# A change to a kernel

A Trainium2 kernel in Tile for eight cores. Each change is traced through the code before it is run; then its result is given, and at the end why.

## The inputs

From the reference program:

~~~python
kernel_name = 'mk_adj_resnorm_d1_adj_r2_4fba0b'
_drawn_inputs = setup_float32
def setup_float32(seed: int=0):
    np.random.seed(seed)
    _w = jnp.asarray
    def _rec_inputs():
        import jax
        import jax.numpy as jnp
        _gk = jax.random.key(0)
        x = -0.001547 + 1.001 * jax.random.normal(jax.random.fold_in(_gk, 1), (2048, 64), jnp.float32)
        _w = (1.0 + jnp.arange(2048, dtype=jnp.float32)) ** (-0.5)
        _w = _w / _w.mean()
        _pij = jnp.clip(0.000976562 * _w[:, None] * _w[None, :], 0.0, 1.0)
        _a = jax.random.uniform(jax.random.fold_in(_gk, 2), (2048, 2048)) < _pij
        _a = jnp.logical_or(_a, jnp.eye(2048, dtype=bool))
        _af = _a.astype(jnp.float32)
        _af = _af * jax.random.uniform(jax.random.fold_in(_gk, 3), (2048, 2048), jnp.float32, 0.05, 1)
        adj = _af
        return (x, adj)
    x, adj = _rec_inputs()
    def _L0_gnn_setup():
        import jax, jax.numpy as jnp
        import numpy as np
        def _laplacian(A):
            d = jnp.sum(A, axis=-1)
            dinv = 1.0 / jnp.sqrt(d)
            return A * dinv[:, None] * dinv[None, :]
        def _poly(A, theta):
            t = jax.nn.sigmoid(theta)
            N = A.shape[-1]
            P = jnp.eye(N, dtype=A.dtype)
            seg = P
            for i in range(theta.shape[0]):
                seg = seg @ A
                P = P + seg * t[i]
            return P
        key = jax.random.key(0)
        k1, k2, k3, k4 = jax.random.split(key, 4)
        N, DIN, DOUT, K_CHEB = (2048, 64, 64, 2)
        return {'x': jax.random.normal(k1, (N, DIN), dtype=jnp.float32), 'A': jax.random.uniform(k2, (N, N), dtype=jnp.float32), 'theta': jax.random.normal(k3, (K_CHEB,), dtype=jnp.float32), 'W': jax.random.normal(k4, (DOUT, DIN), dtype=jnp.float32) / np.float32(np.sqrt(DIN)), 'b': jnp.zeros((DOUT,), dtype=jnp.float32), 'k': 4}
    _L0_gnn_all = _L0_gnn_setup()
    _L0_gnn_in = {k: v for k, v in _L0_gnn_all.items() if k in ('theta', 'W', 'b')}
    del _L0_gnn_all
    return {'x': x, 'adj': adj, 'L0_gnn_theta': _L0_gnn_in['theta'], 'L0_gnn_W': _L0_gnn_in['W'], 'L0_gnn_b': _L0_gnn_in['b']}
def setup_float32(seed=0):
    import zlib
    import numpy as np
    out = dict(_drawn_inputs(seed))
    spreads = {'L0_gnn_b': (0.0, 0.1)}
    factors = {'L0_gnn_theta': 64.0}
    for name, (base, spread) in spreads.items():
        noise = np.random.default_rng([zlib.crc32(name.encode()), seed]).standard_normal(out[name].shape)
        drawn = base * np.exp(spread * noise) if base else spread * noise
        out[name] = jnp.asarray(drawn.astype(out[name].dtype))
    for name, factor in factors.items():
        out[name] = (out[name] * factor).astype(out[name].dtype)
    return out
def setup_inputs():
    return {k: jnp.asarray(v).astype(jnp.bfloat16) for k, v in setup_float32(0).items()}
~~~

## The kernel

This version passes the check below.

~~~python
import concourse.bass as bass
from concourse import mybir
from concourse.masks import make_identity
F32 = mybir.dt.float32
BF = mybir.dt.bfloat16
U32 = mybir.dt.uint32
I32 = mybir.dt.int32
ALU = mybir.AluOpType
ACTF = mybir.ActivationFunctionType
N, P, KT, D = 2048, 128, 16, 64
DEPTH = 3
def input_shard_spec():
    return {}
def kernel(tc, ins, outs):
    nc = tc.nc
    x, adj = ins["x"], ins["adj"]
    theta, W, b = ins["L0_gnn_theta"], ins["L0_gnn_W"], ins["L0_gnn_b"]
    out = outs[0]
    groups = [list(range(8))]
    pid = nc.partition_id()
    own = pid * 256
    with (
        tc.sbuf_pool(name="sb", bufs=1) as sb,
        tc.psum_pool(name="ps", bufs=1) as ps,
        tc.tile_pool(name="dr", bufs=1, space=bass.MemoryType.DRAM) as dr,
        tc.manual_schedule(engines={mybir.EngineType.PE, mybir.EngineType.DVE, mybir.EngineType.Activation, mybir.EngineType.SP}),
    ):
        def after(dep, on):
            tc.add_manual_dep(
                dep.ins,
                on.ins.name,
                mybir.DependencyInfo(mybir.DependencyClass.Sync, mybir.DependencyReason.DATA),
                reason="bounded load queue",
            )
        aown = sb.tile([P, 2, N], BF, name="aown")
        A = [[sb.tile([P, 4, 512], BF, name=f"A{n}_{g}") for g in range(4)] for n in range(4)]
        av = adj.rearrange("(g k p) c -> g p k c", g=4, p=P)
        def loadA(n, g, eng=None):
            return (eng or nc.sync).dma_start(out=A[n][g][:], in_=av[g][:, :, n * 512 : (n + 1) * 512])
        nc.scalar.preload_act_table(ACTF.Sigmoid)
        th = sb.tile([P, 2], BF, name="th")
        nc.scalar.dma_start(out=th[:], in_=theta[:].unsqueeze(0).broadcast_to([P, 2]))
        xa = sb.tile([P, 4, 4, D], BF, name="xa")
        nc.scalar.dma_start(out=xa[:], in_=x.rearrange("(g p k) d -> p g k d", p=P, k=4))
        for q in range(4):
            iown = nc.sync.dma_start(
                out=aown[:, :, q * 512 : (q + 1) * 512],
                in_=adj[bass.ds(own, 256), q * 512 : (q + 1) * 512].rearrange("(t p) c -> p t c", p=P),
            )
        wsb = sb.tile([D, D], BF, name="wsb")
        nc.scalar.dma_start(out=wsb[:], in_=W[:, :])
        loadA(0, 0)
        loadA(0, 1)
        ident = sb.tile([P, P], BF, name="ident")
        make_identity(nc, ident[:])
        ones = sb.tile([P, 1], BF, name="ones")
        nc.vector.memset(ones[:], 1.0)
        rev = sb.tile([P, N], I32, name="rev")
        nc.gpsimd.iota(rev[:], pattern=[[-1, N]], base=N - 1, channel_multiplier=0)
        t01 = sb.tile([P, 2], F32, name="t01")
        nc.scalar.activation(t01[:], th[:], ACTF.Sigmoid)
        nc.scalar.preload_act_table(ACTF.Sqrt)
        onec = sb.tile([P, 1], F32, name="onec")
        nc.vector.memset(onec[:], 1.0)
        epsc = sb.tile([P, 1], F32, name="epsc")
        nc.vector.memset(epsc[:], 1e-5)
        def rsqrt(dst, src, nm, cols, bias=0.0):
            r = sb.tile([P, cols], F32, name=nm + "_sq")
            nc.scalar.activation(r[:], src, ACTF.Sqrt, bias=bias)
            nc.vector.reciprocal(dst, r[:])
        def hilo(src, cols, nm):
            hl = sb.tile([P, cols, 2], BF, name=nm)
            nc.vector.tensor_copy(hl[:, :, 0], src)
            nc.vector.tensor_sub(hl[:, :, 1], src, hl[:, :, 0])
            return hl
        dall = sb.tile([P, 8, 2], F32, name="dall")
        gall = sb.tile([P, 8, 2], F32, name="gall")
        crow = sb.tile([P, 8, 256], F32, name="crow")
        oall = [sb.tile([P, 8, D], BF, name=f"oall{t}") for t in range(2)]
        with (
            tc.collective(
                replica_groups=groups,
                shared_outs=[dall[:], gall[:], crow[:], oall[0][:], oall[1][:]],
                sems=5,
            ) as cc,
        ):
            AT = [sb.tile([P, 4, 256], BF, name=f"AT{q}") for q in range(4)]
            at = lambda k, t: AT[k // 4][:, k % 4, t * P : (t + 1) * P]
            pd = ps.tile([P, 2], F32, name="pd", tag="sp")
            def dmm(q):
                for t in range(2):
                    for k in range(q * 4, q * 4 + 4):
                        nc.tensor.matmul(
                            pd[:, t : t + 1], at(k, t), ones[:], start=(k == 0 and t == 0), stop=(k == KT - 1), skip_group_check=True
                        )
            for q in range(4):
                for t in range(2):
                    pt = ps.tile([P, 4, P], BF, name=f"pt{q}{t}", tag="acc", bufs=5)
                    for kk in range(4):
                        k = q * 4 + kk
                        nc.tensor.transpose(pt[:, kk, :], aown[:, t, k * P : (k + 1) * P], ident[:])
                    if t == 0:
                        nc.scalar.copy(AT[q][:, :, :P], pt[:])
                    else:
                        nc.vector.tensor_copy(AT[q][:, :, P:], pt[:])
                if q:
                    dmm(q - 1)
            dmm(3)
            down = sb.tile([P, 2], F32, name="down")
            idown = nc.vector.tensor_copy(down[:], pd[:])
            cc.remote_dma_broadcast_einops(dall[:], down[:], remote_sem=cc.sems[0], repeat="R p c -> S p R c")
            cc.wait_inc(cc.sems[0], 16, acquire=[dall[:]])
            dv = dall[:].rearrange("p r t -> p (r t)")
            i02 = loadA(0, 2)
            after(i02, idown)
            chain = [i02, loadA(0, 3)]
            brow = sb.tile([P, D], BF, name="brow")
            nc.sync.dma_start(out=brow[:], in_=b[:].unsqueeze(0).broadcast_to([P, D]))
            xown = sb.tile([P, 2, D], BF, name="xown")
            nc.sync.dma_start(out=xown[:], in_=x[bass.ds(own, 256), :].rearrange("(t p) d -> p t d", p=P))
            rdo = sb.tile([P, 2], F32, name="rdo")
            nc.vector.reciprocal(rdo[:], down[:])
            dinvo = sb.tile([P, 2], F32, name="dinvo")
            rsqrt(dinvo[:], down[:], "dinvo", 2)
            zd = dr.tile([N, D], F32, name="zd")
            wT = sb.tile([D, D], BF, name="wT")
            pwT = ps.tile([D, D], BF, name="pwT", tag="tr", bufs=2)
            nc.tensor.transpose(pwT[:], wsb[:], ident[:D, :D])
            nc.scalar.copy(wT[:], pwT[:])
            zs = sb.tile([P, KT, D], F32, name="zs")
            zb = sb.tile([P, 4, D], BF, name="zb")
            xT = sb.tile([D, KT, P], BF, name="xT")
            for h in range(2):
                pxT = ps.tile([D, 8, P], BF, name=f"pxT{h}", tag="tr", bufs=2)
                for kk in range(8):
                    nc.tensor.transpose(pxT[:, kk, :], xa[:, h * 2 + kk // 4, kk % 4, :], ident[:])
                if h == 0:
                    nc.vector.tensor_copy(xT[:, h * 8 : h * 8 + 8, :], pxT[:])
                else:
                    nc.scalar.copy(xT[:, h * 8 : h * 8 + 8, :], pxT[:])
            def zpart(h):
                pz = ps.tile([P, 8, D], F32, name=f"pz{h}", tag="tr", bufs=2)
                for kk in range(8):
                    nc.tensor.matmul(pz[:, kk, :], xT[:, h * 8 + kk, :], wT[:], start=True, stop=True)
                nc.scalar.copy(zs[:, h * 8 : h * 8 + 8, :], pz[:])
                if h == 1:
                    nc.scalar.copy(zb[:], pz[:, 4:8, :])
            rd = sb.tile([P, KT], F32, name="rd")
            dinv = sb.tile([P, KT], F32, name="dinv")
            ATs = [sb.tile([P, 256], BF, name=f"ATs{k}") for k in range(KT)]
            def scale(k0, k1):
                for k in range(k0, k1):
                    nc.vector.tensor_scalar(ATs[k][:], AT[k // 4][:, k % 4, :], rd[:, k : k + 1], t01[:, 1:2], op0=ALU.mult, op1=ALU.mult)
            nc.vector.reciprocal(rd[:], dv)
            scale(0, 1)
            rsqrt(dinv[:], dv, "dinv", KT)
            dinvhl = hilo(dinv[:], KT, "dinvhl")
            scale(1, 11)
            T = [sb.tile([P, N], F32, name=f"T{t}") for t in range(2)]
            def T_act(t):
                nc.scalar.activation(T[t][:], aown[:, t, :], ACTF.Copy, scale=t01[:, 0:1])
            def T_diag(t):
                blk = T[t][:, bass.ds(own + t * P, P)]
                nc.vector.scalar_tensor_tensor(blk, ident[:], down[:, t : t + 1], blk, op0=ALU.mult, op1=ALU.add)
            pieces = [(t, n * 512, 512) for n in range(3) for t in range(2)] + [(0, 1536, 512), (1, 1536, 256), (1, 1792, 256)]
            cva = [sb.tile([P, 24], F32, name=f"cva{t}") for t in range(2)]
            cvb = [sb.tile([P, 16 + 8 * t], F32, name=f"cvb{t}") for t in range(2)]
            slots = [cva[t][:, n * 8 : n * 8 + 8] for n in range(3) for t in range(2)]
            slots += [cvb[0][:, 8:16], cvb[1][:, 8:16], cvb[1][:, 16:24]]
            tails = [sb.tile([P, 512], F32, name=f"tail{t}") for t in range(2)]
            accs = {}
            def mm2(k0, k1):
                for k in range(k0, k1):
                    mm(0, k, k + 1)
                    mm(1, k, k + 1)
            def mm(pi, k0, k1):
                t, c0, w = pieces[pi]
                if k0 == 0:
                    accs[pi] = ps.tile([P, 512], F32, name=f"acc{pi}", tag="acc", bufs=5)
                n, o = divmod(c0, 512)
                for k in range(k0, k1):
                    nc.tensor.matmul(
                        accs[pi][:, :w], ATs[k][:, t * P : (t + 1) * P], A[n][k // 4][:, k % 4, o : o + w], start=(k == 0), stop=(k == KT - 1)
                    )
            crf = crow[:].rearrange("p r c -> p (r c)")
            uas = {}
            def post_add(pi):
                t, c0, w = pieces[pi]
                uas[pi] = sb.tile([P, 512], F32, name=f"ua{pi}", tag="ua", bufs=4)
                nc.vector.tensor_add(uas[pi][:, :w], accs[pi][:, :w], T[t][:, c0 : c0 + w])
            scs = {}
            def post_mul(pi, eng):
                t, c0, w = pieces[pi]
                if c0 >= 1536:
                    scs[pi] = tails[t][:, c0 - 1536 : c0 - 1536 + w]
                else:
                    sc = sb.tile([P, 512], F32, name=f"sc{pi}", tag="sc", bufs=3)
                    scs[pi] = sc[:]
                eng.tensor_tensor(scs[pi], uas[pi][:, :w], crf[:, c0 : c0 + w], op=ALU.mult)
            def post_tag(pi):
                t, c0, w = pieces[pi]
                si = scs[pi].bitcast(I32)
                nc.vector.scalar_tensor_tensor(si, si, -N, rev[:, c0 : c0 + w], op0=ALU.bitwise_and, op1=ALU.bitwise_or)
            def post_max(pi):
                nc.vector.max(slots[pi], scs[pi])
            def matvec_pe(vec_hl, nm):
                pm = ps.tile([P, 2, 2], F32, name=nm, tag="sp")
                for t in range(2):
                    for k in range(KT):
                        nc.tensor.matmul(pm[:, t, :], at(k, t), vec_hl[:, k, :], start=(k == 0), stop=(k == KT - 1))
                return pm
            def hsum(pm, nm):
                r = sb.tile([P, 2], F32, name=nm + "s")
                nc.vector.tensor_reduce(r[:], pm[:], axis=mybir.AxisListType.X, op=ALU.add)
                return r
            zpart(0)
            zpart(1)
            mm2(0, 1)
            pu = hsum(matvec_pe(dinvhl, "pu"), "pu")
            g_ = sb.tile([P, 2], F32, name="g_")
            ig = nc.vector.tensor_mul(g_[:], pu[:], rdo[:])
            cc.remote_dma_broadcast_einops(gall[:], g_[:], remote_sem=cc.sems[1], repeat="R p c -> S p R c")
            cc.wait_inc(cc.sems[1], 16, acquire=[gall[:]])
            for n in range(1, 4):
                for g in range(4):
                    i = loadA(n, g)
                    after(i, ig if n == 1 and g == 0 else chain[-DEPTH])
                    chain.append(i)
            s1 = sb.tile([P, 2], F32, name="s1")
            nc.vector.tensor_scalar(s1[:], pu[:], t01[:, 0:1], None, op0=ALU.mult)
            scale(11, 16)
            nc.sync.dma_start(out=zd[:].rearrange("(g p k) d -> p g k d", p=P, k=4), in_=zs[:].rearrange("p (g k) d -> p g k d", k=4))
            mm2(1, 5)
            ghl = hilo(gall[:].rearrange("p r t -> p (r t)"), KT, "ghl")
            pw = hsum(matvec_pe(ghl, "pw"), "pw")
            s2 = sb.tile([P, 2], F32, name="s2")
            nc.vector.scalar_tensor_tensor(s2[:], pw[:], t01[:, 1:2], s1[:], op0=ALU.mult, op1=ALU.add)
            s3 = sb.tile([P, 2], F32, name="s3")
            nc.vector.tensor_mul(s3[:], s2[:], dinvo[:])
            d2i = sb.tile([P, 2], F32, name="d2i")
            rsqrt(d2i[:], s3[:], "d2i", 2, onec[:])
            co = sb.tile([P, 2], F32, name="co")
            nc.vector.tensor_mul(co[:], d2i[:], dinvo[:])
            c3 = sb.tile([P, 2, 3], BF, name="c3")
            cr1 = sb.tile([P, 2], F32, name="cr1")
            nc.vector.tensor_copy(c3[:, :, 0], co[:])
            nc.vector.tensor_sub(cr1[:], co[:], c3[:, :, 0])
            nc.vector.tensor_copy(c3[:, :, 1], cr1[:])
            nc.vector.tensor_sub(c3[:, :, 2], cr1[:], c3[:, :, 1])
            T_act(0)
            mm2(5, 10)
            pc = ps.tile([P, 256], F32, name="pc", tag="sp")
            for t in range(2):
                for h in range(3):
                    nc.tensor.matmul(
                        pc[:, t * P : (t + 1) * P], c3[:, t, h : h + 1].broadcast_to([P, P]), ident[:], start=(h == 0), stop=(h == 2)
                    )
            crown = sb.tile([P, 256], F32, name="crown")
            nc.scalar.copy(crown[:], pc[:])
            cc.remote_dma_broadcast_einops(crow[:], crown[:], remote_sem=cc.sems[2], repeat="R p c -> S p R c")
            cc.wait_inc(cc.sems[2], 16, acquire=[crow[:]])
            T_act(1)
            mm2(10, 16)
            for pi in range(2, len(pieces)):
                mm(pi, 0, 16)
            xb = sb.tile([P, 2, D], F32, name="xb")
            def gather(t):
                va = cvb[t][:, 0:8]
                nc.vector.max(va, cva[t][:])
                idx = sb.tile([P, 4], U32, name=f"idx{t}")
                nc.vector.tensor_scalar(
                    idx[:], cvb[t][:, 0:4].bitcast(U32), N - 1, N - 1, op0=ALU.bitwise_and, op1=ALU.bitwise_xor
                )
                zg = []
                for j in range(4):
                    z_ = sb.tile([P, D], F32, name=f"zg{t}{j}")
                    nc.gpsimd.indirect_dma_start(
                        out=z_[:], out_offset=None, in_=zd[:], in_offset=bass.IndirectOffsetOnAxis(ap=idx[:, j : j + 1], axis=0)
                    )
                    zg.append(z_)
                return zg
            def select(t):
                vf = sb.tile([P, 8], F32, name=f"vf{t}")
                nc.vector.max(vf[:], cvb[t][:])
                return vf[:, 3:4]
            def mask(t, thr):
                m = sb.tile([P, P, 4], BF, name=f"m{t}")
                tl = tails[t][:].rearrange("p (j k) -> p j k", k=4)
                for h in range(2):
                    hs = slice(h * 2, h * 2 + 2)
                    nc.vector.scalar_tensor_tensor(m[:, :, hs], tl[:, :, hs], thr, tl[:, :, hs], op0=ALU.is_ge, op1=ALU.mult)
                return m
            def mask_pool(t, thr):
                m = sb.tile([P, P, 4], BF, name=f"m{t}")
                mf = m[:].rearrange("p j k -> p (j k)")
                keep = sb.tile([P, 512], BF, name=f"keep{t}")
                nc.gpsimd.tensor_scalar(keep[:], tails[t][:], thr, None, op0=ALU.is_ge)
                nc.gpsimd.tensor_tensor(mf, tails[t][:], keep[:], op=ALU.mult)
                return m
            def weights(t, thr):
                wa = sb.tile([P, 4], F32, name=f"wa{t}")
                v4 = cvb[t][:, 0:4]
                nc.vector.scalar_tensor_tensor(wa[:], v4, thr, v4, op0=ALU.is_ge, op1=ALU.mult)
                wc = sb.tile([P, 4], F32, name=f"wc{t}")
                nc.vector.tensor_scalar(wc[:], wa[:], co[:, t : t + 1], None, op0=ALU.mult)
                return wc
            def tail_pe(t, m):
                mT = sb.tile([P, 4, P], BF, name=f"mT{t}")
                py = ps.tile([P, D], F32, name=f"py{t}", tag="sp")
                for h in range(2):
                    pm = ps.tile([P, 2, P], BF, name=f"pm{t}{h}", tag="tr", bufs=2)
                    for kk in range(2):
                        nc.tensor.transpose(pm[:, kk, :], m[:, :, h * 2 + kk], ident[:])
                    nc.scalar.copy(mT[:, h * 2 : h * 2 + 2, :], pm[:])
                for k in range(4):
                    nc.tensor.matmul(py[:], mT[:, k, :], zb[:, k, :], start=(k == 0), stop=(k == 3))
                return py
            def chain_y(t, wc, zg):
                cur = xb[:, t, :]
                for j in range(4):
                    nx = sb.tile([P, D], F32, name=f"y{t}{j}")
                    nc.vector.scalar_tensor_tensor(nx[:], zg[j][:], wc[:, j : j + 1], cur, op0=ALU.mult, op1=ALU.add)
                    cur = nx[:]
                    yield cur
            def finish(t, cur, py):
                y = sb.tile([P, D], F32, name=f"yf{t}")
                nc.vector.scalar_tensor_tensor(y[:], py[:], co[:, t : t + 1], cur, op0=ALU.mult, op1=ALU.add)
                yield
                st = sb.tile([P, 6], F32, name=f"st{t}")
                nc.vector.bn_stats(st[:], y[:])
                yield
                mv = sb.tile([P, 2], F32, name=f"mv{t}")
                nc.vector.bn_aggr(mv[:], st[:])
                yield
                rs = sb.tile([P, 1], F32, name=f"rs{t}")
                rsqrt(rs[:], mv[:, 1:2], f"rs{t}", 1, epsc[:])
                yield
                o = sb.tile([P, D], BF, name=f"o{t}")
                nc.vector.tensor_scalar(o[:], y[:], mv[:, 0:1], rs[:], op0=ALU.subtract, op1=ALU.mult)
                cc.remote_dma_broadcast_einops(oall[t][:], o[:], remote_sem=cc.sems[3 + t], repeat="R p c -> S p R c")
                cc.wait_inc(cc.sems[3 + t], 16, acquire=[oall[t][:]])
            def seq(*fs):
                for f, a in fs:
                    f(a)
            def vmul(pi):
                post_mul(pi, nc.vector)
            T_diag(0)
            T_diag(1)
            post_add(0)
            post_add(1)
            for t in range(2):
                nc.vector.tensor_add(xb[:, t, :], xown[:, t, :], brow[:])
            seq((vmul, 0), (vmul, 1), (post_tag, 0), (post_add, 2), (post_tag, 1), (post_max, 0), (vmul, 2), (post_max, 1))
            seq((post_tag, 2), (post_add, 3), (post_max, 2), (vmul, 3), (post_tag, 3), (post_max, 3))
            seq((post_add, 4), (vmul, 4), (post_tag, 4), (post_max, 4))
            zg0 = gather(0)
            seq((post_add, 5), (vmul, 5), (post_tag, 5), (post_max, 5))
            zg1 = gather(1)
            seq((post_add, 6), (vmul, 6), (post_tag, 6), (post_max, 6))
            post_add(7)
            thr0 = select(0)
            m0 = mask_pool(0, thr0)
            vmul(7)
            wc0 = weights(0, thr0)
            post_tag(7)
            post_max(7)
            post_add(8)
            cy0 = chain_y(0, wc0, zg0)
            next(cy0)
            vmul(8)
            next(cy0)
            post_tag(8)
            next(cy0)
            post_max(8)
            cur0 = next(cy0)
            thr1 = select(1)
            m1 = mask(1, thr1)
            py0 = tail_pe(0, m0)
            py1 = tail_pe(1, m1)
            wc1 = weights(1, thr1)
            f0 = finish(0, cur0, py0)
            for cur1 in chain_y(1, wc1, zg1):
                next(f0)
            list(f0)
            list(finish(1, cur1, py1))
        ov = out.rearrange("(r t p) d -> t p r d", t=2, p=P)
        for t in range(2):
            nc.sync.dma_start(out=ov[t], in_=oall[t][:])
~~~

## The check

Each version is built for the chip and then run in the instruction-level simulator with its race detector on. The run must end, and the outputs must be finite and agree with the reference within bounds. A version can fail by a data race, a semaphore race, a deadlock, NaN or inf, wrong values, a read of memory that it has not written, or a refusal by the build. The simulator fills memory that was never written with NaN and refuses most reads of bytes that still belong to an earlier tile. Tile gives a tile its slot at its first write; tiles of one tag take their slots in the order in which the code first writes them, while other ready work may be reordered; a deadlock over slots is found when the kernel is built. The race detector takes semaphore waits and drains, with what follows from them, as order. Queue order serves between TensorE's matmuls and transposes, except in the row-tile case below; on another engine it does not order a compute instruction's write after an earlier compute instruction's read, whatever the distance. It also counts as data races, when nothing orders them, two engines on one PSUM bank and 32-partition quadrant, reads included; two matmuls from different row tiles of one tiling mode into one bank and quadrant; and two Pool instructions in which different Q7 cores both read or both write the same 16 partitions, the cores being counted from each operand's start partition. A wait on an engine's compute instruction covers its earlier compute instructions. Most reads of SBUF or PSUM bytes last written under another tensor's name are refused, padding included.

## Change 1, to the kernel above

~~~diff
--- before.py
+++ after.py
@@ -40,17 +40,23 @@
         nc.scalar.preload_act_table(ACTF.Sigmoid)
         th = sb.tile([P, 2], BF, name="th")
         nc.scalar.dma_start(out=th[:], in_=theta[:].unsqueeze(0).broadcast_to([P, 2]))
-        xa = sb.tile([P, 4, 4, D], BF, name="xa")
-        nc.scalar.dma_start(out=xa[:], in_=x.rearrange("(g p k) d -> p g k d", p=P, k=4))
-        for q in range(4):
-            iown = nc.sync.dma_start(
-                out=aown[:, :, q * 512 : (q + 1) * 512],
-                in_=adj[bass.ds(own, 256), q * 512 : (q + 1) * 512].rearrange("(t p) c -> p t c", p=P),
+        OWN = [(0, 512), (512, 512), (1024, 512), (1536, 256), (1792, 256)]
+        for c0, w in OWN:
+            nc.sync.dma_start(
+                out=aown[:, :, c0 : c0 + w],
+                in_=adj[bass.ds(own, 256), c0 : c0 + w].rearrange("(t p) c -> p t c", p=P),
             )
         wsb = sb.tile([D, D], BF, name="wsb")
-        nc.scalar.dma_start(out=wsb[:], in_=W[:, :])
+        nc.sync.dma_start(out=wsb[:], in_=W[:, :])
+        xa = sb.tile([P, 4, 4, D], BF, name="xa")
+        nc.sync.dma_start(out=xa[:], in_=x.rearrange("(g p k) d -> p g k d", p=P, k=4))
         loadA(0, 0)
         loadA(0, 1)
+        wz = sb.tile([P, 512], BF, name="wz")
+        nc.vector.memset(wz[:], 0.0)
+        warm = ps.tile([P, 512], F32, name="warm", tag="tr", bufs=2)
+        for _ in range(7):
+            nc.tensor.matmul(warm[:], wz[:, :P], wz[:], start=True, stop=True)
         ident = sb.tile([P, P], BF, name="ident")
         make_identity(nc, ident[:])
         ones = sb.tile([P, 1], BF, name="ones")
@@ -87,25 +93,28 @@
             AT = [sb.tile([P, 4, 256], BF, name=f"AT{q}") for q in range(4)]
             at = lambda k, t: AT[k // 4][:, k % 4, t * P : (t + 1) * P]
             pd = ps.tile([P, 2], F32, name="pd", tag="sp")
-            def dmm(q):
+            def dmm(k0, k1):
                 for t in range(2):
-                    for k in range(q * 4, q * 4 + 4):
+                    for k in range(k0, k1):
                         nc.tensor.matmul(
                             pd[:, t : t + 1], at(k, t), ones[:], start=(k == 0 and t == 0), stop=(k == KT - 1), skip_group_check=True
                         )
-            for q in range(4):
+            pend = None
+            for c0, w in OWN:
+                k0, k1 = c0 // P, (c0 + w) // P
                 for t in range(2):
-                    pt = ps.tile([P, 4, P], BF, name=f"pt{q}{t}", tag="acc", bufs=5)
-                    for kk in range(4):
-                        k = q * 4 + kk
-                        nc.tensor.transpose(pt[:, kk, :], aown[:, t, k * P : (k + 1) * P], ident[:])
+                    pt = ps.tile([P, 4, P], BF, name=f"pt{k0}{t}", tag="acc", bufs=5)
+                    for k in range(k0, k1):
+                        nc.tensor.transpose(pt[:, k - k0, :], aown[:, t, k * P : (k + 1) * P], ident[:])
+                    dst = AT[k0 // 4][:, k0 % 4 : k0 % 4 + k1 - k0, t * P : (t + 1) * P]
                     if t == 0:
-                        nc.scalar.copy(AT[q][:, :, :P], pt[:])
+                        nc.scalar.copy(dst, pt[:, : k1 - k0, :])
                     else:
-                        nc.vector.tensor_copy(AT[q][:, :, P:], pt[:])
-                if q:
-                    dmm(q - 1)
-            dmm(3)
+                        nc.vector.tensor_copy(dst, pt[:, : k1 - k0, :])
+                if pend:
+                    dmm(*pend)
+                pend = (k0, k1)
+            dmm(*pend)
             down = sb.tile([P, 2], F32, name="down")
             idown = nc.vector.tensor_copy(down[:], pd[:])
             cc.remote_dma_broadcast_einops(dall[:], down[:], remote_sem=cc.sems[0], repeat="R p c -> S p R c")
@@ -122,12 +131,12 @@
             nc.vector.reciprocal(rdo[:], down[:])
             dinvo = sb.tile([P, 2], F32, name="dinvo")
             rsqrt(dinvo[:], down[:], "dinvo", 2)
-            zd = dr.tile([N, D], F32, name="zd")
+            zd = dr.tile([N, D], BF, name="zd")
             wT = sb.tile([D, D], BF, name="wT")
             pwT = ps.tile([D, D], BF, name="pwT", tag="tr", bufs=2)
             nc.tensor.transpose(pwT[:], wsb[:], ident[:D, :D])
             nc.scalar.copy(wT[:], pwT[:])
-            zs = sb.tile([P, KT, D], F32, name="zs")
+            zs = sb.tile([P, KT, D], BF, name="zs")
             zb = sb.tile([P, 4, D], BF, name="zb")
             xT = sb.tile([D, KT, P], BF, name="xT")
             for h in range(2):
@@ -144,7 +153,12 @@
                     nc.tensor.matmul(pz[:, kk, :], xT[:, h * 8 + kk, :], wT[:], start=True, stop=True)
                 nc.scalar.copy(zs[:, h * 8 : h * 8 + 8, :], pz[:])
                 if h == 1:
-                    nc.scalar.copy(zb[:], pz[:, 4:8, :])
+                    pzb = ps.tile([P, 4, D], F32, name="pzb", tag="tr", bufs=2)
+                    for k in range(4):
+                        nc.tensor.matmul(
+                            pzb[:, k, :], xT[:, 12:16, k * 32 : k * 32 + 32].rearrange("d k p -> d p k"), wT[:], start=True, stop=True
+                        )
+                    nc.scalar.copy(zb[:], pzb[:])
             rd = sb.tile([P, KT], F32, name="rd")
             dinv = sb.tile([P, KT], F32, name="dinv")
             ATs = [sb.tile([P, 256], BF, name=f"ATs{k}") for k in range(KT)]
@@ -162,11 +176,11 @@
             def T_diag(t):
                 blk = T[t][:, bass.ds(own + t * P, P)]
                 nc.vector.scalar_tensor_tensor(blk, ident[:], down[:, t : t + 1], blk, op0=ALU.mult, op1=ALU.add)
-            pieces = [(t, n * 512, 512) for n in range(3) for t in range(2)] + [(0, 1536, 512), (1, 1536, 256), (1, 1792, 256)]
+            pieces = [(t, n * 512, 512) for n in range(3) for t in range(2)] + [(0, 1536, 256), (0, 1792, 256), (1, 1536, 256), (1, 1792, 128), (1, 1920, 128)]
             cva = [sb.tile([P, 24], F32, name=f"cva{t}") for t in range(2)]
-            cvb = [sb.tile([P, 16 + 8 * t], F32, name=f"cvb{t}") for t in range(2)]
+            cvb = [sb.tile([P, 24 + 8 * t], F32, name=f"cvb{t}") for t in range(2)]
             slots = [cva[t][:, n * 8 : n * 8 + 8] for n in range(3) for t in range(2)]
-            slots += [cvb[0][:, 8:16], cvb[1][:, 8:16], cvb[1][:, 16:24]]
+            slots += [cvb[t][:, 8 * j : 8 * j + 8] for t, j in ((0, 1), (0, 2), (1, 1), (1, 2), (1, 3))]
             tails = [sb.tile([P, 512], F32, name=f"tail{t}") for t in range(2)]
             accs = {}
             def mm2(k0, k1):
@@ -186,7 +200,7 @@
             uas = {}
             def post_add(pi):
                 t, c0, w = pieces[pi]
-                uas[pi] = sb.tile([P, 512], F32, name=f"ua{pi}", tag="ua", bufs=4)
+                uas[pi] = sb.tile([P, 512], F32, name=f"ua{pi}", tag="ua", bufs=5)
                 nc.vector.tensor_add(uas[pi][:, :w], accs[pi][:, :w], T[t][:, c0 : c0 + w])
             scs = {}
             def post_mul(pi, eng):
@@ -226,10 +240,11 @@
                     i = loadA(n, g)
                     after(i, ig if n == 1 and g == 0 else chain[-DEPTH])
                     chain.append(i)
+                if n == 2:
+                    nc.sync.dma_start(out=zd[:].rearrange("(g p k) d -> p g k d", p=P, k=4), in_=zs[:].rearrange("p (g k) d -> p g k d", k=4))
             s1 = sb.tile([P, 2], F32, name="s1")
             nc.vector.tensor_scalar(s1[:], pu[:], t01[:, 0:1], None, op0=ALU.mult)
             scale(11, 16)
-            nc.sync.dma_start(out=zd[:].rearrange("(g p k) d -> p g k d", p=P, k=4), in_=zs[:].rearrange("p (g k) d -> p g k d", k=4))
             mm2(1, 5)
             ghl = hilo(gall[:].rearrange("p r t -> p (r t)"), KT, "ghl")
             pw = hsum(matvec_pe(ghl, "pw"), "pw")
@@ -271,60 +286,53 @@
                 nc.vector.tensor_scalar(
                     idx[:], cvb[t][:, 0:4].bitcast(U32), N - 1, N - 1, op0=ALU.bitwise_and, op1=ALU.bitwise_xor
                 )
-                zg = []
+                zg = sb.tile([P, 4, D], BF, name=f"zg{t}")
                 for j in range(4):
-                    z_ = sb.tile([P, D], F32, name=f"zg{t}{j}")
                     nc.gpsimd.indirect_dma_start(
-                        out=z_[:], out_offset=None, in_=zd[:], in_offset=bass.IndirectOffsetOnAxis(ap=idx[:, j : j + 1], axis=0)
+                        out=zg[:, j, :], out_offset=None, in_=zd[:], in_offset=bass.IndirectOffsetOnAxis(ap=idx[:, j : j + 1], axis=0)
                     )
-                    zg.append(z_)
                 return zg
             def select(t):
                 vf = sb.tile([P, 8], F32, name=f"vf{t}")
                 nc.vector.max(vf[:], cvb[t][:])
                 return vf[:, 3:4]
             def mask(t, thr):
-                m = sb.tile([P, P, 4], BF, name=f"m{t}")
-                tl = tails[t][:].rearrange("p (j k) -> p j k", k=4)
+                m = sb.tile([P, 512], BF, name=f"m{t}")
                 for h in range(2):
-                    hs = slice(h * 2, h * 2 + 2)
-                    nc.vector.scalar_tensor_tensor(m[:, :, hs], tl[:, :, hs], thr, tl[:, :, hs], op0=ALU.is_ge, op1=ALU.mult)
-                return m
-            def mask_pool(t, thr):
-                m = sb.tile([P, P, 4], BF, name=f"m{t}")
-                mf = m[:].rearrange("p j k -> p (j k)")
-                keep = sb.tile([P, 512], BF, name=f"keep{t}")
-                nc.gpsimd.tensor_scalar(keep[:], tails[t][:], thr, None, op0=ALU.is_ge)
-                nc.gpsimd.tensor_tensor(mf, tails[t][:], keep[:], op=ALU.mult)
-                return m
+                    hs = slice(h * 256, h * 256 + 256)
+                    yield m
+                    nc.vector.scalar_tensor_tensor(m[:, hs], tails[t][:, hs], thr, tails[t][:, hs], op0=ALU.is_ge, op1=ALU.mult)
+                yield m
             def weights(t, thr):
                 wa = sb.tile([P, 4], F32, name=f"wa{t}")
                 v4 = cvb[t][:, 0:4]
                 nc.vector.scalar_tensor_tensor(wa[:], v4, thr, v4, op0=ALU.is_ge, op1=ALU.mult)
-                wc = sb.tile([P, 4], F32, name=f"wc{t}")
-                nc.vector.tensor_scalar(wc[:], wa[:], co[:, t : t + 1], None, op0=ALU.mult)
-                return wc
-            def tail_pe(t, m):
+                return wa
+            def early(t, wa, zg):
+                pr = sb.tile([P, 4, D], BF, name=f"pr{t}")
+                if t == 0:
+                    nc.gpsimd.tensor_tensor(pr[:], zg[:], wa[:].unsqueeze(2).broadcast_to([P, 4, D]), op=ALU.mult)
+                else:
+                    for j in range(4):
+                        nc.scalar.activation(pr[:, j, :], zg[:, j, :], ACTF.Copy, scale=wa[:, j : j + 1])
+                return pr
+            def tail_pe(t, m, pr):
                 mT = sb.tile([P, 4, P], BF, name=f"mT{t}")
-                py = ps.tile([P, D], F32, name=f"py{t}", tag="sp")
+                py = ps.tile([P, D], F32, name=f"py{t}", tag="acc", bufs=5)
                 for h in range(2):
                     pm = ps.tile([P, 2, P], BF, name=f"pm{t}{h}", tag="tr", bufs=2)
                     for kk in range(2):
-                        nc.tensor.transpose(pm[:, kk, :], m[:, :, h * 2 + kk], ident[:])
+                        k = h * 2 + kk
+                        nc.tensor.transpose(pm[:, kk, :], m[:, k * P : (k + 1) * P], ident[:])
                     nc.scalar.copy(mT[:, h * 2 : h * 2 + 2, :], pm[:])
+                for j in range(4):
+                    nc.tensor.matmul(py[:], ident[:], pr[:, j, :], start=(j == 0), stop=False)
                 for k in range(4):
-                    nc.tensor.matmul(py[:], mT[:, k, :], zb[:, k, :], start=(k == 0), stop=(k == 3))
+                    nc.tensor.matmul(py[:], mT[:, k, :], zb[:, k, :], start=False, stop=(k == 3))
                 return py
-            def chain_y(t, wc, zg):
-                cur = xb[:, t, :]
-                for j in range(4):
-                    nx = sb.tile([P, D], F32, name=f"y{t}{j}")
-                    nc.vector.scalar_tensor_tensor(nx[:], zg[j][:], wc[:, j : j + 1], cur, op0=ALU.mult, op1=ALU.add)
-                    cur = nx[:]
-                    yield cur
-            def finish(t, cur, py):
+            def finish(t, py):
                 y = sb.tile([P, D], F32, name=f"yf{t}")
-                nc.vector.scalar_tensor_tensor(y[:], py[:], co[:, t : t + 1], cur, op0=ALU.mult, op1=ALU.add)
+                nc.vector.scalar_tensor_tensor(y[:], py[:], co[:, t : t + 1], xb[:, t, :], op0=ALU.mult, op1=ALU.add)
                 yield
                 st = sb.tile([P, 6], F32, name=f"st{t}")
                 nc.vector.bn_stats(st[:], y[:])
@@ -356,33 +364,27 @@
             zg0 = gather(0)
             seq((post_add, 5), (vmul, 5), (post_tag, 5), (post_max, 5))
             zg1 = gather(1)
-            seq((post_add, 6), (vmul, 6), (post_tag, 6), (post_max, 6))
-            post_add(7)
+            seq((post_add, 6), (vmul, 6), (post_tag, 6), (post_add, 7), (post_max, 6), (vmul, 7), (post_tag, 7), (post_max, 7))
+            post_add(8)
             thr0 = select(0)
-            m0 = mask_pool(0, thr0)
-            vmul(7)
-            wc0 = weights(0, thr0)
-            post_tag(7)
-            post_max(7)
-            post_add(8)
-            cy0 = chain_y(0, wc0, zg0)
-            next(cy0)
             vmul(8)
-            next(cy0)
+            wa0 = weights(0, thr0)
             post_tag(8)
-            next(cy0)
+            g0 = mask(0, thr0)
+            next(g0)
+            next(g0)
             post_max(8)
-            cur0 = next(cy0)
+            m0 = next(g0)
+            seq((post_add, 9), (vmul, 9), (post_add, 10), (post_tag, 9), (vmul, 10), (post_max, 9), (post_tag, 10), (post_max, 10))
             thr1 = select(1)
-            m1 = mask(1, thr1)
-            py0 = tail_pe(0, m0)
-            py1 = tail_pe(1, m1)
-            wc1 = weights(1, thr1)
-            f0 = finish(0, cur0, py0)
-            for cur1 in chain_y(1, wc1, zg1):
-                next(f0)
-            list(f0)
-            list(finish(1, cur1, py1))
+            wa1 = weights(1, thr1)
+            m1 = list(mask(1, thr1))[0]
+            pr0 = early(0, wa0, zg0)
+            py0 = tail_pe(0, m0, pr0)
+            pr1 = early(1, wa1, zg1)
+            py1 = tail_pe(1, m1, pr1)
+            list(finish(0, py0))
+            list(finish(1, py1))
         ov = out.rearrange("(r t p) d -> t p r d", t=2, p=P)
         for t in range(2):
             nc.sync.dma_start(out=ov[t], in_=oall[t][:])
~~~

### Trace

1. The hunks in order.
- Loads: `aown` arrives in five column blocks (512, 512, 512, 256, 256). `wsb` and `xa` move from the ACT queue to SP. New `wz` (SBUF) and `warm` (PSUM tag `tr`) take seven matmuls.
- Transposes: the loop runs over `OWN`. `pt{k0}{t}` has tag `acc`, partly filled for the 256-wide blocks; `dmm` takes a k range.
- `zd` and `zs` become BF.
- `zb` now comes from `pzb` (tag `tr`), with a permuted stationary operand.
- `pieces` grows to 11, `cvb` to 24 and 32 columns, and `slots` follows; `ua` gets 5 buffers.
- The `zd` store moves into the load loop after n=2.
- `zg` is one BF tile per t, `mask` is a generator with contiguous columns, `early` makes `pr`, `py` moves to tag `acc`, and `finish` folds in `xb`.
- The final sequence is rewritten.

2. Warm-up. `nc.vector.memset(wz[:], 0.0)` writes all 512 columns before `nc.tensor.matmul(warm[:], wz[:, :P], wz[:], ...)` reads them. The output is 512 fp32 = 2048 bytes, one bank. Seven writes of one bank by one engine keep program order, which the Trainium skill's PSUM page states for matmuls. Nobody reads `warm`.
Does it disturb the `tr` rotation? First writes run warm, pwT, pxT0, pxT1, pz0, pz1, pzb, then pm00, pm01, pm10, pm11. With two slots, pxT0 follows warm on PE alone. Each later tile needs the copy of the tile two before it: pz0 needs the DVE copy of pxT0, pzb the ACT copy of pz0. All those copies stand earlier in the code, so no cycle forms. The warm matmuls span all 128 rows, and no different row tile of one mode meets them in that bank.

3. Transpose loop. First trip: (0,512) gives k0=0, k1=4, dst `AT[0][:, 0:4, ...]`. Trip four: (1536,256) gives 12..14, dst `AT[3][:, 0:2]`. The last: 14..16, dst `AT[3][:, 2:4]`. `pt[:, : k1 - k0, :]` reads only the two blocks written, so unfilled padding is not read. Names are 00, 01, 40, 41, 80, 81, 120, 121, 140, 141: distinct.
The `dmm` calls are (0,4), (4,8), (8,12), (12,14), then (14,16). `start` is true only at k=0, t=0; it clears the bank's bits, so column 1 overwrites on its first matmul and adds after that. `stop` falls at k=15. `down` is complete.

4. `xa`, `wsb` on SP: their readers are transposes through the same tiles, so the tracked dependence is kept. `iown` had no other use in the printed code.

5. `zb` row order. `xT[d, 12+kk, p]` holds row 1536+4p+kk, since `xa` splits rows as (g p k). The new operand for block k takes p in k*32..k*32+31 and orders (p, k). Column m=4p'+kk is row 1536+4(32k+p')+kk = 1536+128k+m. So `zb[m, k]` is row 1536+128k+m.
The new mask block `m[:, k*P:(k+1)*P]` has columns 1536+128k+c. They match for k=0 (1536) and k=3 (1920..2047).
Is the operand legal? Dim 0 is 64 partitions, and the free dims are [1,32] and [128,4] steps, 128 columns in all. The Trainium skill's SBUF page describes an operand as one start and step/count pairs, and a compute-engine operand has room for them. Whether the builder's matmul wants a two-dimensional stationary operand is not printed; this stays a small risk.
Four `start=True` matmuls into disjoint columns of one bank are each a complete group, so clearing bits harms nothing.

6. Store of `zd`. `zs` is written by ACT in `zpart(0)` and `zpart(1)`, both earlier in the code than the loop. SP stops at the store until ACT has copied; ACT there needs `xT`, `wT` and `dall`, none of which depends on A blocks with n=3. No cycle. The gathers read `zd` by its tile, with matching BF dtype and 64-element rows.

7. Pieces. Indices 6..10 are (0,1536,256), (0,1792,256), (1,1536,256), (1,1792,128), (1,1920,128). Slots 6,7 are `cvb[0]` 8:16 and 16:24; 8..10 are `cvb[1]` 8:16, 16:24, 24:32. `gather` fills 0:8. Are all columns written before `select`? `select(0)` follows `post_max` 7 and `select(1)` follows `post_max` 10, so both read whole, written tiles.
`acc` sees ten pt, eleven acc, two py over five slots. acc5 waits for `post_add(0)`, which needs pieces already computed. py0 comes after `post_add(10)`. With `ua`, each `vmul` is issued within two adds, well inside five. `sc` is used only by pieces 0..5, in the old order.

8. The generator. The first `next(g0)` allocates `m` and stops before any write; the second performs columns 0:256; the third performs 256:512 and yields. Thus `m0` is full. `list(mask(1, thr1))[0]` runs to the end. Tail columns for t=0 are complete after `post_tag(7)`.

9. `early`. For t=0, GpSimd multiplies BF `zg` by fp32 `wa` broadcast along D: SBUF only, legal for that engine; core k works on its own partitions. It waits for all four gathers through `zg`. For t=1, ACT uses Copy with a [P,1] scale, the form `T_act` has; the Trainium skill says copy is in every table set. All four `pr` slices are written before PE reads them.

10. `py`. `start=(j == 0)` opens the bank; three ident matmuls and four mask matmuls add, `stop` at k=3. No other start touches that bank while it is open. Algebra: before, xb + Σ z·wa·co + co·py; now co·(Σ z·wa + py) + xb. Equal, with extra bf16 rounding of `pr` and the gathered z; thresholds and indices are untouched, and `zb` was already bf16. Does PE wait on something behind it? pr0 waits on gathers whose indices stand earlier on DVE; `finish` follows. ACT's pr1 precedes the pm1 copies and needs only the gathers and `wa1`.

11. Space: added wz 1024, ua 2048, pr 1024, cvb 64 bytes; removed zs 2048, zg 1024, `y` tiles 2048, `keep` 1024. It shrinks. PSUM stays at 1+5+2 = 8 banks.

12. No fault was found. The riskiest new access is the permuted stationary operand of `pzb`, whose row order is closed by `m[:, k * P : (k + 1) * P]`. The residue is a builder rule on that operand, then rounding. The forecast is a pass.

Verdict before the run: it passes the check (chance of passing: 86 in 100).

### Result

The version was refused by the build.

~~~text
AssertionError: matmul: the stationary operand (lhsT) lowers to [[2048, 64], [1, 32], [128, 4]], which must be a [K, M] pattern with exactly one free dimension (got 3 dims including the partition dim); slice or rearrange lhsT so its free dims merge (the compiler back end: "RHS AP can only have one free dimension")
~~~

## Trying a fix

The build refuses a matmul whose lhsT lowers to `[[2048, 64], [1, 32], [128, 4]]`. All three pairs belong to the `pzb` operand: `xT` has rows of 16·128 = 2048 elements on 64 partitions, and `xT[:, 12:16, k * 32 : k * 32 + 32].rearrange("d k p -> d p k")` leaves 32 columns at step 1 outside 4 at step 128. These cannot merge, since 4·128 is not 1. Step 5 left this rule open as a risk. The change's new `pzb` matmul set it off. The repair must supply the same column order as one run: one copy places xT[d, 12+kk, p] at column 4p+kk, then plain 128-column slices serve. Restoring the old `zb` order would give up the contiguous mask. The other printed stationary operands and transpose inputs have one free dimension.

~~~diff
--- before.py
+++ after.py
@@ -154,8 +154,10 @@
                 nc.scalar.copy(zs[:, h * 8 : h * 8 + 8, :], pz[:])
                 if h == 1:
+                    xq = sb.tile([D, 4 * P], BF, name="xq")
+                    nc.scalar.copy(xq[:].rearrange("d (p k) -> d p k", k=4), xT[:, 12:16, :].rearrange("d k p -> d p k"))
                     pzb = ps.tile([P, 4, D], F32, name="pzb", tag="tr", bufs=2)
                     for k in range(4):
                         nc.tensor.matmul(
-                            pzb[:, k, :], xT[:, 12:16, k * 32 : k * 32 + 32].rearrange("d k p -> d p k"), wT[:], start=True, stop=True
+                            pzb[:, k, :], xq[:, k * P : (k + 1) * P], wT[:], start=True, stop=True
                         )
                     nc.scalar.copy(zb[:], pzb[:])
~~~

Each `pzb` operand becomes 64 partitions by 128 unit-step columns, and column 128k+m of `xq` is row 1536+128k+m, as the mask blocks need. The ACT copy follows the ACT write of `xT` and waits on nothing later, so no cycle forms. `xq` adds 1024 bytes per partition, less than the change freed. What remains is a fault that the refusal hid in later code, such as the broadcast Pool product or the `py` group; none was found. Chance of passing: 85 in 100.

The patched version passed the check.

The run confirms that the patched version builds and passes, though it was not run on a chip; the added copy and the new slices were tested together only. The patch cures the fault: the permuted order is now really made in `xq`. It costs one ScalarE copy and a 1024-byte tile, and keeps the whole change. The added copy could instead read `pxT1`, beside the copy that fills `xT`, whose own order the `pz` matmuls and the `zd` store still need; that form was not run.

## Why change 1 failed

Outside DoubleRow, a matmul's stationary operand must lower to a [K, M] pattern with one free dimension. The rule comes from the message. Before the change, `zb` was copied from `pz`, whose stationary operand `xT[:, h * 8 + kk, :]` is one contiguous block of columns, and the mask took the strided order instead. A copy on ScalarE may keep several free dims, as the passing run shows, so the permutation can be made there.

On a chip. The build refuses this version, so no program exists and nothing reaches a chip.

The trace in hindsight. Step 5 went wrong. It worked out the right shape, then passed it on the ground that a compute-engine operand "has room for them". That was drawn from the SBUF page's general account of step/count pairs, which describes the encoding; room in the encoding does not mean that the matmul takes such a stationary operand. The step noted the doubt about a two-dimensional stationary operand and set it aside as a small risk; step 12 named it again as the residue.

The printed code gave a warning: every other stationary operand (for example `at(k, t)`, `xT[:, h * 8 + kk, :]`, `ATs[k][:, t * P : (t + 1) * P]`, `mT[:, k, :]`) has one free dim, and this alone did not. The patched version brings it into line with them. The row order that step 5 derived was right, and the patched version keeps it.

Step 11's `zg` saving is right: eight fp32 tiles of 256 bytes against two BF tiles of 512 bytes save 1024. Its list leaves out the two removed `wc` tiles of 16 bytes each, which add to the shrinkage.

To carry over. When a change rearranges a matmul's stationary operand, write out its step/count list and test whether the free dims merge into one; if they do not, the build refuses it, and the permutation has to be made elsewhere, for example in a copy that fills the tile.
